# A change to a kernel

A Trainium2 kernel in Tile for eight cores. Each change is traced through the code before it is run; then its result is given, and at the end why.

## The inputs

From the reference program:

~~~python
kernel_name = 'mk_seq_postln_d1_jaxref_r8_02c4b4'
_drawn_inputs = setup_float32
def setup_float32(seed: int=0):
    np.random.seed(seed)
    _w = jnp.asarray
    def _L0_attn_setup():
        import jax, jax.numpy as jnp
        import numpy as np
        DIM = 128
        HEADS = 16
        DIM_HEAD = DIM // HEADS
        LATENT = DIM // 4
        SCALE = DIM_HEAD ** (-0.5)
        key = jax.random.key(0)
        ks = jax.random.split(key, 8)
        B, S = (2, 256)
        init = lambda k, shape, fan_in: jax.random.normal(k, shape, jnp.float32) * fan_in ** (-0.5)
        return {'x': jax.random.normal(ks[0], (B, S, DIM), jnp.float32), 'Wq': init(ks[1], (DIM, DIM), DIM), 'bq': jnp.zeros((DIM,), jnp.float32), 'Wl': init(ks[2], (DIM, LATENT), DIM), 'bl': jnp.zeros((LATENT,), jnp.float32), 'Wk': init(ks[3], (LATENT, DIM), LATENT), 'bk': jnp.zeros((DIM,), jnp.float32), 'Wv': init(ks[4], (LATENT, DIM), LATENT), 'bv': jnp.zeros((DIM,), jnp.float32), 'Wo': init(ks[5], (DIM, DIM), DIM), 'bo': jnp.zeros((DIM,), jnp.float32)}
    _L0_attn_in = _L0_attn_setup()
    def _L0_ffn_setup():
        import jax, jax.numpy as jnp
        import numpy as np
        B, L, H, E, FF, C = (4, 256, 128, 8, 512, 2)
        key = jax.random.key(0)
        ks = jax.random.split(key, 6)
        s = 0.02
        return {'x': jax.random.normal(ks[0], (B, L, H), dtype=jnp.float32), 'Wg': jax.random.normal(ks[1], (H, E), dtype=jnp.float32) * s, 'W1': jax.random.normal(ks[2], (E, H, FF), dtype=jnp.float32) * s, 'b1': jnp.zeros((E, FF), dtype=jnp.float32), 'W2': jax.random.normal(ks[3], (E, FF, H), dtype=jnp.float32) * s, 'b2': jnp.zeros((E, H), dtype=jnp.float32)}
    _L0_ffn_in = _L0_ffn_setup()
    _d = {'L0_attn_x': _L0_attn_in['x'], 'L0_attn_Wq': _L0_attn_in['Wq'], 'L0_attn_bq': _L0_attn_in['bq'], 'L0_attn_Wl': _L0_attn_in['Wl'], 'L0_attn_bl': _L0_attn_in['bl'], 'L0_attn_Wk': _L0_attn_in['Wk'], 'L0_attn_bk': _L0_attn_in['bk'], 'L0_attn_Wv': _L0_attn_in['Wv'], 'L0_attn_bv': _L0_attn_in['bv'], 'L0_attn_Wo': _L0_attn_in['Wo'], 'L0_attn_bo': _L0_attn_in['bo'], 'L0_ffn_Wg': _L0_ffn_in['Wg'], 'L0_ffn_W1': _L0_ffn_in['W1'], 'L0_ffn_b1': _L0_ffn_in['b1'], 'L0_ffn_W2': _L0_ffn_in['W2'], 'L0_ffn_b2': _L0_ffn_in['b2']}
    _x0 = _d['L0_attn_x']
    _d['L0_attn_x'] = jax.random.normal(jax.random.fold_in(jax.random.key(0), 1), (16, 256, 128), dtype=_x0.dtype)
    del _x0
    return _d
def setup_float32(seed=0):
    import zlib
    import numpy as np
    out = dict(_drawn_inputs(seed))
    spreads = {'L0_attn_bq': (0.0, 0.436),
     'L0_attn_bl': (0.0, 0.1),
     'L0_attn_bk': (0.0, 0.8),
     'L0_attn_bv': (0.0, 0.1),
     'L0_attn_bo': (0.0, 0.1),
     'L0_ffn_b1': (0.0, 0.427),
     'L0_ffn_b2': (0.0, 0.1)}
    factors = {}
    for name, (base, spread) in spreads.items():
        noise = np.random.default_rng([zlib.crc32(name.encode()), seed]).standard_normal(out[name].shape)
        drawn = base * np.exp(spread * noise) if base else spread * noise
        out[name] = jnp.asarray(drawn.astype(out[name].dtype))
    for name, factor in factors.items():
        out[name] = (out[name] * factor).astype(out[name].dtype)
    return out
def setup_inputs():
    return {k: jnp.asarray(v).astype(jnp.bfloat16) for k, v in setup_float32(0).items()}
~~~

## The kernel

This version passes the check below.

~~~python
import numpy as np
import ml_dtypes
import concourse.bass as bass
from concourse import mybir
from concourse.libnrt import CoreAddress, get_dma_mask_from_physical, logical_to_physical_core_id
BF16 = mybir.dt.bfloat16
FP16 = mybir.dt.float16
F32 = mybir.dt.float32
ALU = mybir.AluOpType
ACTF = mybir.ActivationFunctionType
AX = mybir.AxisListType
ET = mybir.EngineType
DIM = 128
NH = 16
DH = 8
LAT = 32
E = 8
FF = 512
K_SEL = 1024
EPS = 1e-5
SCALE = DH ** -0.5
NCAND = 16
SAFE = 72.0
NITER = 6
GROUPS = [list(range(8))]
def input_shard_spec():
    return {"L0_attn_x": (("core_a", "core_b", "hbm"), None, None)}
def _consts():
    p = np.arange(128)
    ident = np.eye(128, dtype=np.float32)
    heads = (p[:, None] // DH == p[None, :] // DH).astype(np.float32)
    cbf = heads.astype(ml_dtypes.bfloat16)
    cols = []
    c = p % NCAND
    offs = [2.0 * (c + 1) / 17.0 ** (i + 1) for i in range(NITER)] + [np.zeros(128)]
    cols.append(offs[0] - 1.0)
    for i in range(NITER):
        cols.append(offs[i + 1] - offs[i])
    for i in range(NITER):
        cols += [np.full(128, 2.0 / 17.0 ** (i + 1))] * NCAND
    cf = np.stack(cols, axis=1).astype(np.float32)
    cf = np.concatenate([cf, ident], axis=1).astype(np.float32)
    c16 = (p[:, None] % NCAND == np.arange(NCAND)[None, :]).astype(np.float16)
    return cbf, np.ascontiguousarray(cf), c16
def kernel(tc, ins, outs):
    nc = tc.nc
    out = outs[0]
    x_d = ins["L0_attn_x"]
    cbf_np, cf_np, c16_np = _consts()
    cbf_d = nc.inline_tensor(cbf_np, name="k_cbf")
    cf_d = nc.inline_tensor(cf_np, name="k_cf")
    c16_d = nc.inline_tensor(c16_np, name="k_c16")
    NCF = cf_np.shape[1]
    with tc.sbuf_pool(name="w", bufs=1) as wp, tc.sbuf_pool(name="work", bufs=4) as kp, \
            tc.psum_pool(name="small", bufs=1) as smp, tc.manual_schedule(engines={ET.PE, ET.Activation, ET.DVE, ET.Pool, ET.SP}):
        a2a_in = wp.tile([128, 512], F32, name="a2a_in")
        a2a_out = wp.tile([128, 512], F32, name="a2a_out")
        tau_all = wp.tile([128, 8, 1], F32, name="tau_all")
        o_mine = [wp.tile([128, 2, 128], BF16, name=f"o_mine{b}") for b in range(2)]
        o_all = [wp.tile([128, 8, 256], BF16, name=f"o_all{b}") for b in range(2)]
        with tc.collective(replica_groups=GROUPS, shared_outs=[a2a_out[:], tau_all[:], o_all[0][:], o_all[1][:]],
                           sems=5) as cc:
            s_tau, s_a2a, s_out = cc.sems[0], cc.sems[1:3], cc.sems[3:5]
            x_sb = wp.tile([128, 4, 128], BF16, name="x_sb")
            identt = wp.tile([128, 128], BF16, name="identt")
            ident = identt[:]
            heads = wp.tile([128, 128], BF16, name="heads")
            hm = wp.tile([128, NH], F32, name="hm")
            vmask = wp.tile([128, 4], F32, name="vmask")
            wl = wp.tile([128, 128], BF16, name="wl")
            wq = wp.tile([128, 128], BF16, name="wq")
            wk = wp.tile([128, 128], BF16, name="wk")
            wv = wp.tile([128, 128], BF16, name="wv")
            bl = wp.tile([128, 1], BF16, name="bl")
            bq = wp.tile([128, 1], BF16, name="bq")
            bo = wp.tile([128, 128], BF16, name="bo")
            wo = wp.tile([128, 128], BF16, name="wo")
            cf = wp.tile([128, NCF], F32, name="cf")
            m16 = wp.tile([128, NCAND], FP16, name="m16")
            wg = wp.tile([128, E], BF16, name="wg")
            wg0 = wp.tile([128, E], BF16, name="wg0")
            w1 = wp.tile([128, E, FF], BF16, name="w1")
            w10 = wp.tile([128, E, FF], BF16, name="w10")
            w2 = wp.tile([128, E, 4, 128], BF16, name="w2")
            b2z = wp.tile([128, 4, 128], BF16, name="b2z")
            dum = wp.tile([1, 8], F32, name="dum")
            onesb = wp.tile([128, 128], BF16, name="onesb")
            km = wp.tile([128, 2, 4, 256], BF16, name="km")
            nc.gpsimd.memset(identt[:], 0.0)
            nc.gpsimd.affine_select(out=identt[:], in_=identt[:], pattern=[[-1, 128]], compare_op=ALU.not_equal,
                                    fill=1.0, base=0, channel_multiplier=1)
            nc.vector.memset(onesb[:], 1.0)
            nc.vector.memset(dum[:], 0.0)
            nc.vector.memset(wl[:, LAT:128], 0.0)
            nc.vector.memset(bl[:], 0.0)
            nc.vector.memset(bl[LAT:LAT + 1, :], 1.0)
            nc.vector.memset(wk[:], 0.0)
            nc.vector.memset(wv[:], 0.0)
            nc.vector.memset(hm[:], 1.0)
            nc.vector.memset(km[:, 0], 0.0)
            def xload(eng, b):
                eng.dma_start(out=x_sb[:, 2 * b:2 * b + 2, :], in_=x_d[b].rearrange("(p i) d -> p i d", i=2))
            xload(nc.sync, 0)
            nc.scalar.dma_start(out=wl[:, 0:LAT], in_=ins["L0_attn_Wl"][:, :])
            nc.sync.dma_start(out=wq[:], in_=ins["L0_attn_Wq"][:, :])
            nc.scalar.dma_start(out=bl[0:LAT, :], in_=ins["L0_attn_bl"][:].unsqueeze(1))
            nc.sync.dma_start(out=wk[0:LAT, :], in_=ins["L0_attn_Wk"][:, :])
            nc.sync.dma_start(out=bq[:], in_=ins["L0_attn_bq"][:].unsqueeze(1))
            nc.gpsimd.dma_start(out=wk[LAT:LAT + 1, :], in_=ins["L0_attn_bk"][:].unsqueeze(0))
            xload(nc.sync, 1)
            nc.gpsimd.affine_select(out=hm[:], in_=hm[:], pattern=[[-DH, NH]], compare_op=ALU.is_ge,
                                    fill=0.0, base=0, channel_multiplier=1)
            nc.gpsimd.affine_select(out=hm[:], in_=hm[:], pattern=[[DH, NH]], compare_op=ALU.is_ge,
                                    fill=0.0, base=DH - 1, channel_multiplier=-1)
            nc.gpsimd.dma_start(out=wv[0:LAT, :], in_=ins["L0_attn_Wv"][:, :])
            nc.gpsimd.dma_start(out=wv[LAT:LAT + 1, :], in_=ins["L0_attn_bv"][:].unsqueeze(0))
            C0 = 0
            C1 = C0 + 1 + NITER
            C2 = C1 + NITER * NCAND
            identf = cf[:, C2:C2 + 128]
            nc.scalar.activation(dum[:], dum[:], ACTF.Exp)
            gbh = wp.tile([128, 128], BF16, name="gbh")
            gb = wp.tile([128, 4, E], F32, name="gb")
            mhalf = wp.tile([128, 4], F32, name="mhalf")
            half = wp.tile([128, 1], F32, name="half")
            latT = wp.tile([128, 512], BF16, name="latT")
            vaug = wp.tile([128, 4, NH, DH + 1], BF16, name="vaug")
            ht = wp.tile([128, 4, 128], BF16, name="ht")
            nc.vector.memset(vaug[:, :, :, DH:DH + 1], 1.0)
            nc.vector.memset(ht[:, :, 0:1], 1.0)
            nc.vector.memset(bo[:], 0.0)
            nc.vector.memset(gbh[:], 0.0)
            nc.gpsimd.memset(mhalf[:], -0.5)
            nc.gpsimd.memset(half[:], 0.5)
            nc.gpsimd.memset(km[:, 1], 0.0)
            nc.gpsimd.memset(b2z[:], 0.0)
            nc.gpsimd.memset(w10[0:1, :, :], 0.0)
            nc.sync.dma_start(out=wo[:], in_=ins["L0_attn_Wo"][:, :])
            nc.sync.dma_start(out=bo[0:1, :], in_=ins["L0_attn_bo"][:].unsqueeze(0))
            nc.sync.dma_start(out=cf[:], in_=cf_d[:, :])
            nc.sync.dma_start(out=heads[:], in_=cbf_d[:, :])
            nc.sync.dma_start(out=m16[:], in_=c16_d[:, :])
            nc.sync.dma_start(out=wg[:], in_=ins["L0_ffn_Wg"][:, :])
            nc.sync.dma_start(out=wg0[:], in_=ins["L0_ffn_Wg"][0:1, :].broadcast_to([128, E]))
            W1 = ins["L0_ffn_W1"]
            nc.sync.dma_start(out=w1[0:1, :, :], in_=ins["L0_ffn_b1"][:, :].unsqueeze(0))
            for g in range(2):
                es = slice(4 * g, 4 * g + 4)
                nc.sync.dma_start(out=w1[1:128, es, :], in_=W1[es, 1:128, :].rearrange("e h f -> h e f"))
                nc.sync.dma_start(out=w10[1:128, es, :],
                                  in_=W1[es, 0:1, :].rearrange("e h f -> h e f").broadcast_to([127, 4, FF]))
            for g in range(2):
                es = slice(4 * g, 4 * g + 4)
                nc.sync.dma_start(out=w2[:, es], in_=ins["L0_ffn_W2"][es].rearrange("e (c p) h -> p e c h", p=128))
            for t in range(4):
                nc.sync.dma_start(out=b2z[8 * t:8 * t + 8, t, :], in_=ins["L0_ffn_b2"][:, :])
            xT = wp.tile([128, 512], BF16, name="xT")
            qT = wp.tile([128, 512], BF16, name="qT")
            qm = wp.tile([128, 2, 4, 256], BF16, name="qm")
            hT = wp.tile([128, 4, 128], BF16, name="hT")
            def tok(b):
                return slice(b * 256, (b + 1) * 256)
            pools = {}
            def ps_pool(tag):
                return pools.get(tag, smp)
            def warm(n, tag):
                w_ps = ps_pool(tag).tile([128, 128], F32, name="w_ps", tag=tag)
                for _ in range(n):
                    nc.tensor.matmul(w_ps[:], lhsT=onesb[:], rhs=onesb[:], start=True, stop=True)
            def proj_x(b, tag):
                t_ps = smp.tile([128, 256], BF16, name="t_ps", tag=tag)
                for i in range(2):
                    nc.tensor.transpose(t_ps[:, i * 128:(i + 1) * 128], x_sb[:, 2 * b + i, :], ident)
                nc.vector.tensor_copy(xT[:, tok(b)], t_ps[:])
            def proj_lat(b, tag):
                lat_ps = smp.tile([128, 256], F32, name="lat_ps", tag=tag)
                nc.tensor.matmul(lat_ps[:], lhsT=wl[:], rhs=xT[:, tok(b)], start=True, stop=True)
                nc.vector.tensor_scalar(latT[:, tok(b)], lat_ps[:], bl[:], None, op0=ALU.add)
            def mul_q(b, dst):
                nc.tensor.matmul(dst, lhsT=wq[:], rhs=xT[:, tok(b)], start=True, stop=True)
            def proj_q(b, dst, eng):
                if eng is nc.scalar:
                    nc.scalar.activation(qT[:, tok(b)], dst, ACTF.Identity, bias=bq[:])
                else:
                    nc.vector.tensor_scalar(qT[:, tok(b)], dst, bq[:], None, op0=ALU.add)
            def proj_k(b, dst):
                nc.tensor.matmul(dst, lhsT=wk[:], rhs=latT[:, tok(b)], start=True, stop=True)
            def rows_k(b, src, r, eng):
                rows = slice(32 * r, 32 * r + 32)
                if eng is nc.scalar:
                    nc.scalar.copy(km[rows, b, r, :], src[rows, :])
                else:
                    nc.vector.tensor_copy(km[rows, b, r, :], src[rows, :])
            def mask_q(b, v):
                nc.vector.tensor_scalar(qm[:, b, v, :], qT[:, tok(b)], vmask[:, v:v + 1], None, op0=ALU.mult)
            def proj_v(b, tag):
                v_ps = smp.tile([128, 2, 128], F32, name="v_ps", tag=tag)
                for i in range(2):
                    t = 2 * b + i
                    nc.tensor.matmul(v_ps[:, i, :], lhsT=latT[:, t * 128:(t + 1) * 128], rhs=wv[:],
                                     start=True, stop=True)
                nc.vector.tensor_copy(vaug[:, 2 * b:2 * b + 2, :, 0:DH],
                                      v_ps[:].rearrange("p t (h d) -> p t h d", h=NH))
            UNITS = [(b, jb, rp, vp) for b in range(2) for rp in range(2) for vp in range(2) for jb in range(2)]
            s_tiles, p_tiles, pvs = {}, {}, {}
            def scores(g):
                b, jb, rp, vp = UNITS[g]
                s_ps = bigp.tile([128, 2, 2, 256], F32, name="s_ps", tag="bg")
                s_tiles[g] = s_ps
                for ri in range(2):
                    nc.tensor.matmul(s_ps[:, ri], lhsT=km[:, b, 2 * rp + ri, jb * 128:(jb + 1) * 128],
                                     rhs=qm[:, b, 2 * vp:2 * vp + 2, :], start=True, stop=True)
            def expo(g):
                pt = kp.tile([128, 2, 2, 256], BF16, name="pt")
                p_tiles[g] = pt
                nc.scalar.activation(pt[:], s_tiles.pop(g)[:], ACTF.Exp, scale=SCALE)
            def pvmul(g):
                b, jb, rp, vp = UNITS[g]
                blk = 2 * b + jb
                first = g % 8 == 0
                if first:
                    pvs[b] = smp.tile([128, 2, NH, DH + 1], F32, name="pv", tag="B" if b == 0 else "A")
                pv, pt = pvs[b], p_tiles.pop(g)
                for ri in range(2):
                    for vi in range(2):
                        h = 4 * (2 * rp + ri) + 2 * vp + vi
                        for ib in range(2):
                            nc.tensor.matmul(pv[:, ib, h, :], lhsT=pt[:, ri, vi, ib * 128:(ib + 1) * 128],
                                             rhs=vaug[:, blk, h, :], start=first, stop=(jb == 1),
                                             skip_group_check=True)
                            first = False
            ats, ys, mvs, rss, bnd_ps = {}, {}, {}, {}, {}
            at_all = wp.tile([128, 2, 2, 128], BF16, name="at_all")
            def att_norm(b, rp, n=1):
                pv, H2 = pvs[b], n * NH // 2
                hs = slice(rp * NH // 2, rp * NH // 2 + H2)
                rec = kp.tile([128, 2, H2], F32, name="rec")
                nc.vector.reciprocal(rec[:], pv[:, :, hs, DH])
                nc.vector.tensor_tensor(at_all[:, b].rearrange("p i (h d) -> p i h d", h=NH)[:, :, hs, :],
                                        pv[:, :, hs, 0:DH],
                                        rec[:].unsqueeze(3).broadcast_to([128, 2, H2, DH]), op=ALU.mult)
            def att_res(b, tag):
                yx = ps_pool(tag).tile([128, 272], F32, name="y_ps", tag=tag)
                bnd_ps[b] = yx
                y_ps = yx[:, 0:256].rearrange("p (i d) -> p i d", i=2)
                ys[b] = y_ps
                for i in range(2):
                    nc.tensor.matmul(y_ps[:, i, :], lhsT=ident, rhs=x_sb[:, 2 * b + i, :], start=(i == 0), stop=False,
                                     skip_group_check=True)
                    nc.tensor.matmul(y_ps[:, i, :], lhsT=onesb[:], rhs=bo[:], start=False, stop=False,
                                     skip_group_check=True)
            def att_T(b, tag):
                aT_ps = ps_pool(tag).tile([128, 2, 128], BF16, name="aT_ps", tag=tag)
                for i in range(2):
                    nc.tensor.transpose(aT_ps[:, i, :], at_all[:, b, i, :], ident)
                aT = kp.tile([128, 2, 128], BF16, name="aT")
                nc.vector.tensor_copy(aT[:], aT_ps[:])
                ats[b] = aT
            def att_out(b):
                aT = ats.pop(b)
                for i in range(2):
                    nc.tensor.matmul(ys[b][:, i, :], lhsT=aT[:, i, :], rhs=wo[:], start=False, stop=True,
                                     skip_group_check=True)
            def ln_stats(src, key):
                st = kp.tile([128, 2, 6], F32, name="st")
                mv = kp.tile([128, 2, 2], F32, name="mv")
                for i in range(2):
                    nc.vector.bn_stats(st[:, i, :], src[:, i, :])
                for i in range(2):
                    nc.vector.bn_aggr(mv[:, i, :], st[:, i, :])
                ve = kp.tile([128, 2], F32, name="ve")
                nc.vector.tensor_scalar(ve[:], mv[:, :, 1], EPS, None, op0=ALU.add)
                rs = kp.tile([128, 2], F32, name="rs")
                nc.gpsimd.tensor_tensor(rs[:], ve[:], mhalf[:, 0:2], op=ALU.pow)
                mvs[key], rss[key] = mv, rs
            def att_ht(b):
                for i in range(2):
                    nc.vector.tensor_scalar(ht[:, 2 * b + i, 1:128], ys[b][:, i, 1:128], mvs[b][:, i, 0:1],
                                            rss[b][:, i:i + 1], op0=ALU.subtract, op1=ALU.mult)
            h0 = wp.tile([128, 4], BF16, name="h0")
            def att_h0(b):
                for i in range(2):
                    nc.vector.tensor_scalar(h0[:, 2 * b + i:2 * b + i + 1], ys[b][:, i, 0:1], mvs[b][:, i, 0:1],
                                            rss[b][:, i:i + 1], op0=ALU.subtract, op1=ALU.mult)
            def put_h0(b):
                nc.gpsimd.tensor_copy(ht[:, 2 * b:2 * b + 2, 0], h0[:, 2 * b:2 * b + 2])
            def ht_T(b, tag):
                hT_ps = ps_pool(tag).tile([128, 2, 128], BF16, name="hT_ps", tag=tag)
                for i in range(2):
                    nc.tensor.transpose(hT_ps[:, i, :], ht[:, 2 * b + i, :], ident)
                nc.vector.tensor_copy(hT[:, 2 * b:2 * b + 2, :], hT_ps[:])
            hTf = hT[:].rearrange("p t k -> p (t k)")
            def logits(b, tag):
                l_ps = ps_pool(tag).tile([128, 256], F32, name="l_ps", tag=tag)
                nc.tensor.matmul(l_ps[:], lhsT=wgr[:].rearrange("p e c -> p (e c)"), rhs=hTf[:, tok(b)],
                                 start=True, stop=True)
                nc.vector.tensor_copy(a2a_in[:, tok(b)], l_ps[:])
            lt = wp.tile([128, 4, E], F32, name="lt")
            lts = {}
            def logits_T(t):
                if t == 0:
                    lts[0] = smp.tile([128, 4, E], F32, name="lt_ps", tag="B")
                nc.tensor.matmul(lts[0][:, t, :], lhsT=a2a_in[:, t * 128:(t + 1) * 128],
                                 rhs=identf.rearrange("p (e c) -> p e c", c=NCAND)[:, :, 0],
                                 start=True, stop=True)
                if t == 3:
                    nc.vector.tensor_copy(lt[:], lts[0][:])
            wgp = wp.tile([128, E], BF16, name="wgp")
            wgr = wp.tile([128, E, NCAND], BF16, name="wgr")
            w1p = wp.tile([128, E, FF], BF16, name="w1p")
            sq = wp.tile([128, E], BF16, name="sq")
            bnd2 = wp.tile([128, 1], F32, name="bnd2")
            bnd = wp.tile([128, 1], F32, name="bnd")
            off = wp.tile([128, 1 + NITER], F32, name="off")
            stp = wp.tile([128, NITER, NCAND + 1], F32, name="stp")
            def prep_gate():
                nc.vector.tensor_sub(wgp[:], wg[:], wg0[:])
                nc.vector.tensor_copy(wgr[:], wgp[:].unsqueeze(2).broadcast_to([128, E, NCAND]))
                nc.vector.tensor_mul(sq[:], wg[:], wg[:])
            def prep_norm():
                nrm = bnd_ps[0][:, 264:264 + E]
                nc.tensor.matmul(nrm, lhsT=onesb[:], rhs=sq[:], start=False, stop=True, skip_group_check=True)
                nc.vector.tensor_reduce(bnd2[:], nrm, axis=AX.X, op=ALU.max)
                nc.vector.tensor_scalar(bnd2[:], bnd2[:], 128.0 * 1.05, 1e-12, op0=ALU.mult, op1=ALU.add)
                nc.gpsimd.tensor_tensor(bnd[:], bnd2[:], half[:], op=ALU.pow)
            def prep_steps():
                nc.vector.tensor_scalar(off[:], cf[:, C0:C1], bnd[:], None, op0=ALU.mult)
                nc.vector.tensor_scalar(stp[:, :, 0:NCAND], cf[:, C1:C2].rearrange("p (i c) -> p i c", c=NCAND),
                                        bnd[:], None, op0=ALU.mult)
            def prep_w1(e):
                nc.gpsimd.tensor_sub(w1p[:, e, :], w1[:, e, :], w10[:, e, :])
            FU = [(b, e) for b in range(2) for e in range(E)]
            u_tiles, h_tiles, y2s = {}, {}, {}
            ysb = wp.tile([128, E, 4, 128], BF16, name="ysb")
            def ffn1(f, half_):
                b, e = FU[f]
                if half_ == 0:
                    u_tiles[f] = fp.tile([128, 4, 256], F32, name="u_ps", tag="u")
                for c in (2 * half_, 2 * half_ + 1):
                    nc.tensor.matmul(u_tiles[f][:, c, :], lhsT=w1p[:, e, c * 128:(c + 1) * 128], rhs=hTf[:, tok(b)],
                                     start=True, stop=True)
            def gelu(f):
                hid = kp.tile([128, 4, 256], BF16, name="hid")
                h_tiles[f] = hid
                nc.scalar.activation(hid[:], u_tiles.pop(f)[:], ACTF.Gelu)
            def ffn2(f, i):
                b, e = FU[f]
                if i == 0:
                    y2s[f] = fp.tile([128, 2, 128], F32, name="y2", tag="y2")
                hid = h_tiles[f]
                for c in range(4):
                    nc.tensor.matmul(y2s[f][:, i, :], lhsT=hid[:, c, i * 128:(i + 1) * 128], rhs=w2[:, e, c, :],
                                     start=(c == 0), stop=(c == 3))
            def ffn_ev(f):
                b, e = FU[f]
                y2 = y2s.pop(f)
                if f in GATED - GATED_ACT:
                    for i in range(2):
                        nc.vector.tensor_scalar(ysb[:, e, 2 * b + i, :], y2[:, i, :], gb[:, 2 * b + i, e:e + 1],
                                                None, op0=ALU.mult)
                elif f in GATED:
                    for i in range(2):
                        nc.scalar.activation(ysb[:, e, 2 * b + i, :], y2[:, i, :], ACTF.Copy,
                                             scale=gb[:, 2 * b + i, e:e + 1])
                elif f % 4 == 3:
                    nc.scalar.copy(ysb[:, e, 2 * b:2 * b + 2, :], y2[:])
                else:
                    nc.vector.tensor_copy(ysb[:, e, 2 * b:2 * b + 2, :], y2[:])
            cmp = wp.tile([128, 512], FP16, name="cmp")
            srch = {"cand": off[:, 0:1]}
            def send_logits(b):
                inc = cc.remote_dma_broadcast_einops(a2a_out[:, tok(b)], a2a_in[:, tok(b)], remote_sem=s_a2a[b],
                                                     rearrange="R (S c) f -> S (R c) f")
                cc.wait_inc(s_a2a[b], inc, acquire=[a2a_out[:, tok(b)]])
            def search_init():
                n_ps = smp.tile([128, NCAND + 1], F32, name="n_ps", tag="A")
                nc.vector.memset(n_ps[:, NCAND:NCAND + 1], 1e9)
                srch["n"] = n_ps
            def search_first(b):
                if b == 0:
                    srch["cnt2"] = kp.tile([128, 2], FP16, name="cnt2")
                with nc.allow_low_precision(reason="counts up to 512 are exact in fp16"):
                    nc.vector.tensor_scalar(cmp[:, tok(b)], a2a_out[:, tok(b)], srch["cand"], 0.0, op0=ALU.is_ge,
                                            op1=ALU.add, accum_out=srch["cnt2"][:, b:b + 1])
                if b == 0:
                    nc.vector.tensor_add(stp[:, 0, NCAND:NCAND + 1], srch["cand"], off[:, 1:2])
            def search_count(it):
                cnt = kp.tile([128, 1], FP16, name="cnt")
                with nc.allow_low_precision(reason="counts up to 512 are exact in fp16"):
                    nc.vector.tensor_scalar(cmp[:], a2a_out[:], srch["cand"], 0.0, op0=ALU.is_ge, op1=ALU.add,
                                            accum_out=cnt[:])
                srch["cnt"] = cnt
                nc.vector.tensor_add(stp[:, it, NCAND:NCAND + 1], srch["cand"], off[:, it + 1:it + 2])
            def search_sum(it):
                parts = [srch["cnt2"][:, 0:1], srch["cnt2"][:, 1:2]] if it == 0 else [srch["cnt"][:]]
                for k, c in enumerate(parts):
                    nc.tensor.matmul(srch["n"][:, 0:NCAND], lhsT=c.broadcast_to([128, 128]), rhs=m16[:],
                                     start=(k == 0), stop=(k == len(parts) - 1))
            def search_update(it):
                ge = kp.tile([128, NCAND + 1], F32, name="ge")
                cand = kp.tile([128, 1], F32, name="cand")
                nc.vector.scalar_tensor_tensor(ge[:], srch["n"][:], float(K_SEL) - 0.5, stp[:, it, :],
                                               op0=ALU.is_ge, op1=ALU.mult, accum_out=cand[:])
                srch["cand"] = cand[:]
            def search_send():
                inc = cc.remote_dma_broadcast_einops(tau_all[:], srch["cand"], remote_sem=s_tau,
                                                     repeat="R p f -> S p R f")
                cc.wait_inc(s_tau, inc, acquire=[tau_all[:]])
            sg = wp.tile([128, 4, E], F32, name="sg")
            gT = wp.tile([128, 128], BF16, name="gT")
            zs = {}
            def gate_sig():
                nc.scalar.activation(sg[:], lt[:], ACTF.Tanh, scale=0.5)
                nc.vector.tensor_scalar(sg[:], sg[:], 0.5, 0.5, op0=ALU.mult, op1=ALU.add)
            def gates():
                gm = wp.tile([128, 4, E], F32, name="gm")
                nc.vector.tensor_tensor(gm[:], lt[:], tau_all[:].rearrange("p r f -> p (r f)").unsqueeze(1).broadcast_to([128, 4, E]), op=ALU.is_ge)
                nc.vector.tensor_tensor(gb[:], gm[:], sg[:], op=ALU.mult)
                nc.gpsimd.tensor_copy(gbh[:, 0:32].rearrange("p (t e) -> p t e", e=E), gb[:])
            def gates_T():
                gT_ps = smp.tile([128, 128], BF16, name="gT_ps", tag="A")
                nc.tensor.transpose(gT_ps[:], gbh[:], ident)
                nc.vector.tensor_copy(gT[:], gT_ps[:])
            dgs = {}
            def diag(t, e, eng):
                dg = dgp.tile([128, 128], BF16, name="dg", tag=f"dg{t}_{e}")
                dgs[t, e] = dg
                if eng == "v":
                    nc.vector.tensor_scalar(dg[:], ident, gb[:, t, e:e + 1], None, op0=ALU.mult)
                elif eng == "p":
                    nc.gpsimd.tensor_scalar(dg[:], ident, gb[:, t, e:e + 1], 1.0, op0=ALU.mult, op1=ALU.mult)
                else:
                    nc.scalar.activation(dg[:], ident, ACTF.Copy, scale=gb[:, t, e:e + 1])
            def comb_start(b, tag):
                z_ps = smp.tile([128, 2, 128], F32, name="z_ps", tag=tag)
                zs[b] = z_ps
                for i in range(2):
                    t = 2 * b + i
                    nc.tensor.matmul(z_ps[:, i, :], lhsT=ident, rhs=ht[:, t, :], start=(i == 0), stop=False,
                                     skip_group_check=True)
                    nc.tensor.matmul(z_ps[:, i, :], lhsT=gT[:], rhs=b2z[:, t, :], start=False, stop=False,
                                     skip_group_check=True)
            def comb(b, i, e, last):
                t = 2 * b + i
                lhsT = ident if 8 * b + e in GATED else dgs[t, e][:]
                nc.tensor.matmul(zs[b][:, i, :], lhsT=lhsT, rhs=ysb[:, e, t, :], start=False, stop=last,
                                 skip_group_check=True)
            nbs = {}
            def final_bias(b):
                nm = kp.tile([128, 2], F32, name="nm")
                nc.vector.tensor_scalar(nm[:], mvs[2 + b][:, :, 0], -1.0, None, op0=ALU.mult)
                nb = kp.tile([128, 2], F32, name="nb")
                nc.gpsimd.tensor_tensor(nb[:], nm[:], rss[2 + b][:], op=ALU.mult)
                nbs[b] = nb
            def final(b, i, on_act):
                z, mv, rs = zs[b], mvs[2 + b], rss[2 + b]
                if on_act:
                    nc.scalar.activation(o_mine[b][:, i, :], z[:, i, :], ACTF.Identity, scale=rs[:, i:i + 1],
                                         bias=nbs[b][:, i:i + 1])
                else:
                    nc.vector.tensor_scalar(o_mine[b][:, i, :], z[:, i, :], mv[:, i, 0:1], rs[:, i:i + 1],
                                            op0=ALU.subtract, op1=ALU.mult)
            def phys(arm, r):
                return logical_to_physical_core_id(arm.logical - arm.logical % 8 + r, arm.node_id_4)
            def deliver(b):
                ov = out[:, :, :].rearrange("(r b) (p i) d -> b p r (i d)", r=8, b=2, i=2)[b]
                mine = o_mine[b][:].rearrange("p t h -> p (t h)")
                engines = [ET.Pool, ET.SP] if b == 0 else [ET.Pool, ET.SP, ET.Activation]
                for arm in tc.SwitchCoreId(engines, n=512):
                    me = arm.logical % 8
                    if me == 0:
                        inc = sum(get_dma_mask_from_physical(phys(arm, r), phys(arm, 0)).bit_count()
                                  for r in range(1, 8))
                        if b == 0:
                            nc.sync.dma_start(out=ov[:, 0], in_=mine)
                            cc.wait_inc(s_out[b], inc, acquire=[o_all[b][:]])
                            nc.sync.dma_start(out=ov[:, 1:8], in_=o_all[b][:, 1:8])
                        else:
                            nc.scalar.dma_start(out=ov[:, 0], in_=mine)
                            cc.wait_inc(s_out[b], inc, acquire=[o_all[b][:]])
                            nc.sync.dma_start(out=ov[:, 1:5], in_=o_all[b][:, 1:5])
                            nc.scalar.dma_start(out=ov[:, 5:8], in_=o_all[b][:, 5:8])
                    else:
                        to = CoreAddress.from_physical(phys(arm, 0))
                        cc.remote_dma(o_all[b][:, me, :], mine, remote_sem=s_out[b], pid=to.pnc, routing_id=to.rid,
                                      dma_engine_mask=get_dma_mask_from_physical(phys(arm, me), phys(arm, 0)))
            mk = wp.tile([128, 2], F32, name="mk")
            flag = wp.tile([1, 1], mybir.dt.int32, name="flag")
            def k_max(b, src):
                nc.vector.tensor_reduce(mk[:, b:b + 1], src, axis=AX.X, op=ALU.max, apply_absolute_value=True)
            prod = wp.tile([128, 1], BF16, name="prod")
            overs = wp.tile([128, 1], BF16, name="overs")
            def bound_prod():
                mq = wp.tile([128, 1], F32, name="mq")
                nc.vector.tensor_reduce(mq[:], qT[:], axis=AX.X, op=ALU.max, apply_absolute_value=True)
                nc.vector.scalar_tensor_tensor(prod[:], mk[:, 0:1], mk[:, 1:2], mq[:], op0=ALU.max, op1=ALU.mult)
            def bound_heads():
                hs = bnd_ps[0][:, 256:257]
                nc.tensor.matmul(hs, lhsT=heads[:], rhs=prod[:], start=False, stop=True, skip_group_check=True)
                nc.vector.tensor_scalar(overs[:], hs, SAFE / SCALE, None, op0=ALU.is_gt)
            def bound_flag():
                n_over = bnd_ps[0][0:1, 258:259]
                nc.tensor.matmul(n_over, lhsT=overs[:], rhs=onesb[:, 0:1], start=False, stop=True,
                                 skip_group_check=True)
                nc.vector.tensor_copy(flag[:], n_over)
            def attention_max():
                with tc.For_i(0, 2, 1) as b, tc.For_i(0, 2, 1) as i, tc.For_i(0, 4, 1) as r:
                    s_ps = bigp.tile([128, 4, 256], F32, name="sx_ps", tag="bg")
                    for v in range(4):
                        nc.tensor.matmul(s_ps[:, v, :],
                                         lhsT=qm[:].rearrange("p b v t -> p (b v t)")[
                                             :, bass.ds(b * 1024 + i * 128 + v * 256, 128)],
                                         rhs=km[:].rearrange("p b r t -> p (b r t)")[
                                             :, bass.ds(b * 1024 + r * 256, 256)], start=True, stop=True)
                    nm = xp.tile([128, 4], F32, name="nm")
                    nc.vector.tensor_reduce(nm[:], s_ps[:], axis=AX.X, op=ALU.max)
                    nc.vector.tensor_scalar(nm[:], nm[:], -SCALE, None, op0=ALU.mult)
                    px = xp.tile([128, 4, 256], BF16, name="px")
                    for v in range(4):
                        nc.scalar.activation(px[:, v, :], s_ps[:, v, :], ACTF.Exp, scale=SCALE, bias=nm[:, v:v + 1])
                    t_ps = bigp.tile([128, 8, 128], BF16, name="tx_ps", tag="bg")
                    for k in range(8):
                        nc.tensor.transpose(t_ps[:, k, :], px[:, k // 2, (k % 2) * 128:(k % 2 + 1) * 128], ident)
                    pT = xp.tile([128, 8, 128], BF16, name="pT")
                    nc.vector.tensor_copy(pT[:], t_ps[:])
                    o_ps = bigp.tile([128, 4, DH + 1], F32, name="ox_ps", tag="bg")
                    D1 = DH + 1
                    for k in range(8):
                        nc.tensor.matmul(o_ps[:, k // 2, :], lhsT=pT[:, k, :],
                                         rhs=vaug[:].rearrange("p t h d -> p (t h d)")[
                                             :, bass.ds(b * (2 * NH * D1) + r * (4 * D1)
                                                        + ((k % 2) * NH + k // 2) * D1, D1)],
                                         start=(k % 2 == 0), stop=(k % 2 == 1))
                    nc.vector.tensor_copy(
                        pvs[1][:].rearrange("p i h d -> p (i h d)")[
                            :, bass.ds(i * (NH * D1) + r * (4 * D1), 4 * D1)].rearrange("p (h d) -> p h d", d=D1),
                        o_ps[:])
                    rx = xp.tile([128, 4], F32, name="rx")
                    nc.vector.reciprocal(rx[:], o_ps[:, :, DH])
                    nc.vector.tensor_tensor(
                        at_all[:].rearrange("p b i f -> p (b i f)")[
                            :, bass.ds(b * 256 + i * 128 + r * 32, 32)].rearrange("p (h d) -> p h d", d=DH),
                        o_ps[:, :, 0:DH], rx[:].unsqueeze(2).broadcast_to([128, 4, DH]), op=ALU.mult)
            with tc.psum_pool(name="big", bufs=3) as bigp:
                pools["bg"] = bigp
                warm(16, "B")
                proj_x(0, "A")
                q0 = bigp.tile([128, 256], F32, name="q0", tag="bg")
                k0 = bigp.tile([128, 256], F32, name="k0", tag="bg")
                warm(4, "B")
                proj_lat(0, "A")
                nc.vector.tensor_reduce(vmask[:], hm[:].rearrange("p (r v) -> p v r", v=4), axis=AX.X, op=ALU.add)
                mul_q(0, q0[:])
                proj_q(0, q0[:], nc.scalar)
                warm(4, "B")
                proj_k(0, k0[:])
                rows_k(0, k0, 0, nc.scalar)
                rows_k(0, k0, 1, nc.scalar)
                mask_q(0, 0)
                mask_q(0, 1)
                warm(7, "B")
                scores(0)
                scores(1)
                rows_k(0, k0, 2, nc.vector)
                rows_k(0, k0, 3, nc.vector)
                mask_q(0, 2)
                mask_q(0, 3)
                k_max(0, k0[:])
                proj_v(0, "A")
                proj_x(1, "B")
                qk1 = {}
                def side(g):
                    if g == 0:
                        proj_lat(1, "A")
                    elif g == 1:
                        t = smp.tile([128, 2, 256], F32, name="qk1", tag="A")
                        qk1["k"] = t[:, 1, :]
                        mul_q(1, t[:, 0, :])
                        proj_k(1, t[:, 1, :])
                        proj_q(1, t[:, 0, :], nc.vector)
                        for v in range(2):
                            mask_q(1, v)
                        for r in range(2):
                            rows_k(1, t[:, 1, :], r, nc.vector)
                    elif g == 2:
                        for r in range(2, 4):
                            rows_k(1, qk1["k"], r, nc.vector)
                        k_max(1, qk1["k"])
                        for v in range(2, 4):
                            mask_q(1, v)
                    elif g == 5:
                        proj_v(1, "A")
                        bound_prod()
                        prep_w1(0)
                        prep_w1(1)
                        prep_w1(2)
                    elif g == 6:
                        prep_gate()
                    elif g == 7:
                        att_norm(0, 0, 2)
                    elif g == 8:
                        att_T(0, "B")
                    elif g == 9:
                        att_res(0, "B")
                        att_out(0)
                        bound_heads()
                        ln_stats(ys[0], 0)
                    elif g == 10:
                        prep_norm()
                        bound_flag()
                        prep_w1(3)
                    elif g == 11:
                        att_norm(1, 0)
                        att_ht(0)
                        att_h0(0)
                        prep_steps()
                        prep_w1(4)
                    elif g == 13:
                        warm(4, "bg")
                        ht_T(0, "bg")
                    elif g == 14:
                        warm(8, "bg")
                    elif g == 15:
                        att_res(1, "B")
                for g in range(16):
                    expo(g)
                    if g + 2 < 16:
                        scores(g + 2)
                    pvmul(g)
                    side(g)
                    if g == 13:
                        over = nc.values_load(flag[:], engines=[ET.PE, ET.Activation, ET.DVE, ET.Pool, ET.SP])
                with tc.sbuf_pool(name="xp", bufs=2) as xp:
                    with tc.If(over != 0, preferred_fallthrough_block=False):
                        attention_max()
                        att_T(0, "bg")
                        att_res(0, "bg")
                        att_out(0)
                        ln_stats(ys[0], 0)
                        att_ht(0)
                        att_h0(0)
                        ht_T(0, "bg")
            with tc.psum_pool(name="ffn", bufs=2, reuse_waits="tile") as fp, tc.sbuf_pool(name="dgp", bufs=1) as dgp:
                nc.scalar.activation(dum[:], dum[:], ACTF.Gelu)
                GATED = {13, 14, 15}
                GATED_ACT = {13, 14, 15}
                ev = []
                def at(t, fn, *a):
                    ev.append((t, len(ev), fn, a))
                T0, TF = 3.3, 1.07
                at(-1, att_norm, 1, 1)
                at(0.8, att_T, 1, "A")
                at(0.9, ffn1, 0, 0)
                at(1.1, ffn1, 0, 1)
                at(1.5, att_out, 1)
                at(1.6, ffn1, 1, 0)
                at(1.8, ffn1, 1, 1)
                at(1.6, ln_stats, ys, 1)
                at(2.1, logits, 0, "A")
                at(3.0, send_logits, 0)
                at(3.3, att_ht, 1)
                at(4.7, ht_T, 1, "A")
                at(5.2, logits, 1, "A")
                at(5.5, send_logits, 1)
                at(5.55, search_first, 0)
                at(3.31, att_h0, 1)
                at(5.45, put_h0, 0)
                at(5.45, put_h0, 1)
                at(5.51, search_init)
                at(2.1, prep_w1, 5)
                at(2.2, prep_w1, 6)
                at(2.3, prep_w1, 7)
                for t in range(4):
                    at(8.6 + 1.5 * t, logits_T, t)
                at(14.2, gate_sig)
                TS, TI = 7.75, 1.5
                at(TS, search_first, 1)
                for it in range(NITER):
                    if it:
                        at(TS + TI * it, search_count, it)
                    at(TS + TI * it + .74, search_sum, it)
                    at(TS + TI * it + 1.15, search_update, it)
                TE = TS + TI * NITER
                at(TE, search_send)
                TG = TE + 1.2
                at(TG, gates)
                for f in range(16):
                    base = T0 + TF * f
                    at(base - 1.0, gelu, f)
                    if f + 2 < 16:
                        at(base, ffn1, f + 2, 0)
                        at(base + .26, ffn1, f + 2, 1)
                    at(base + .53, ffn2, f, 0)
                    at(base + .79, ffn2, f, 1)
                    at(base + (1.4 if f % 4 == 3 or f in GATED_ACT else 1.1), ffn_ev, f)
                def diags(b, e0, e1, engs):
                    k = 0
                    for e in range(e0, e1):
                        if 8 * b + e in GATED:
                            continue
                        for i in range(2):
                            diag(2 * b + i, e, engs[k % len(engs)])
                            k += 1
                def combine(b, e, last=False):
                    for i in range(2):
                        comb(b, i, e, last)
                at(TG + .3, diags, 0, 0, 1, "v")
                at(TG + .31, diags, 0, 1, 8, "vpv")
                at(TG + .4, gates_T)
                TC = T0 + TF * 15 + .7
                at(TC, comb_start, 0, "A")
                for k, e in enumerate(range(8)):
                    at(TC + .1 * k, combine, 0, e, k == 7)
                TZ = TC + 1
                at(TC, diags, 1, 0, 3, "vp")
                at(TC + .6, diags, 1, 3, 5, "aapa")
                at(TZ, ln_stats, zs, 0)
                at(TZ, final_bias, 0)
                at(TZ, comb_start, 1, "B")
                for k, e in enumerate([0, 1, 5, 6, 2, 3, 4, 7]):
                    at(TZ + .1 + .05 * k, combine, 1, e, k == 7)
                at(TZ + .9, final, 0, 0, True)
                at(TZ + 1.05, final, 0, 1, True)
                at(TZ + 1.1, deliver, 0)
                at(TZ + 1.2, ln_stats, zs, 1)
                at(TZ + 1.3, final_bias, 1)
                at(TZ + 2.3, final, 1, 0, False)
                at(TZ + 2.3, final, 1, 1, True)
                ev.sort(key=lambda q: (q[0], q[1]))
                for _, _, fn, a in ev:
                    if fn is ln_stats:
                        a = (a[0][a[1]], a[1] + (2 if a[0] is zs else 0))
                    fn(*a)
                deliver(1)
~~~

## The check

Each version is built for the chip and then run in the instruction-level simulator with its race detector on. The run must end, and the outputs must be finite and agree with the reference within bounds. A version can fail by a data race, a semaphore race, a deadlock, NaN or inf, wrong values, a read of memory that it has not written, or a refusal by the build. The simulator fills memory that was never written with NaN and refuses most reads of bytes that still belong to an earlier tile. Tile gives a tile its slot at its first write; tiles of one tag take their slots in the order in which the code first writes them, while other ready work may be reordered; a deadlock over slots is found when the kernel is built.

## Change 1, to the kernel above

~~~diff
--- before.py
+++ after.py
@@ -32,7 +32,7 @@
     cbf = heads.astype(ml_dtypes.bfloat16)
     cols = []
     c = p % NCAND
-    offs = [2.0 * (c + 1) / 17.0 ** (i + 1) for i in range(NITER)] + [np.zeros(128)]
+    offs = [2.0 * (c + 1) / 17.0 ** (i + 1) for i in range(NITER)] + [np.full(128, -(2.0 ** -20))]
     cols.append(offs[0] - 1.0)
     for i in range(NITER):
         cols.append(offs[i + 1] - offs[i])
@@ -268,9 +268,9 @@
                     nc.vector.bn_stats(st[:, i, :], src[:, i, :])
                 for i in range(2):
                     nc.vector.bn_aggr(mv[:, i, :], st[:, i, :])
+                rs = kp.tile([128, 2], F32, name="rs")
                 ve = kp.tile([128, 2], F32, name="ve")
                 nc.vector.tensor_scalar(ve[:], mv[:, :, 1], EPS, None, op0=ALU.add)
-                rs = kp.tile([128, 2], F32, name="rs")
                 nc.gpsimd.tensor_tensor(rs[:], ve[:], mhalf[:, 0:2], op=ALU.pow)
                 mvs[key], rss[key] = mv, rs
             def att_ht(b):
@@ -297,13 +297,12 @@
                 nc.vector.tensor_copy(a2a_in[:, tok(b)], l_ps[:])
             lt = wp.tile([128, 4, E], F32, name="lt")
             lts = {}
-            def logits_T(t):
-                if t == 0:
+            def logits_T(b):
+                if b == 0:
                     lts[0] = smp.tile([128, 4, E], F32, name="lt_ps", tag="B")
-                nc.tensor.matmul(lts[0][:, t, :], lhsT=a2a_in[:, t * 128:(t + 1) * 128],
-                                 rhs=identf.rearrange("p (e c) -> p e c", c=NCAND)[:, :, 0],
-                                 start=True, stop=True)
-                if t == 3:
+                for t in (2 * b, 2 * b + 1):
+                    nc.tensor.matmul(lts[0][:, t, :], lhsT=hT[:, t, :], rhs=wgp[:], start=True, stop=True)
+                if b == 1:
                     nc.vector.tensor_copy(lt[:], lts[0][:])
             wgp = wp.tile([128, E], BF16, name="wgp")
             wgr = wp.tile([128, E, NCAND], BF16, name="wgr")
@@ -354,15 +353,11 @@
             def ffn_ev(f):
                 b, e = FU[f]
                 y2 = y2s.pop(f)
-                if f in GATED - GATED_ACT:
-                    for i in range(2):
-                        nc.vector.tensor_scalar(ysb[:, e, 2 * b + i, :], y2[:, i, :], gb[:, 2 * b + i, e:e + 1],
-                                                None, op0=ALU.mult)
-                elif f in GATED:
+                if f in GATED:
                     for i in range(2):
                         nc.scalar.activation(ysb[:, e, 2 * b + i, :], y2[:, i, :], ACTF.Copy,
                                              scale=gb[:, 2 * b + i, e:e + 1])
-                elif f % 4 == 3:
+                elif f in EV_ACT:
                     nc.scalar.copy(ysb[:, e, 2 * b:2 * b + 2, :], y2[:])
                 else:
                     nc.vector.tensor_copy(ysb[:, e, 2 * b:2 * b + 2, :], y2[:])
@@ -435,10 +430,11 @@
                 z_ps = smp.tile([128, 2, 128], F32, name="z_ps", tag=tag)
                 zs[b] = z_ps
                 for i in range(2):
-                    t = 2 * b + i
-                    nc.tensor.matmul(z_ps[:, i, :], lhsT=ident, rhs=ht[:, t, :], start=(i == 0), stop=False,
+                    nc.tensor.matmul(z_ps[:, i, :], lhsT=ident, rhs=ht[:, 2 * b + i, :], start=(i == 0), stop=False,
                                      skip_group_check=True)
-                    nc.tensor.matmul(z_ps[:, i, :], lhsT=gT[:], rhs=b2z[:, t, :], start=False, stop=False,
+            def comb_bias(b):
+                for i in range(2):
+                    nc.tensor.matmul(zs[b][:, i, :], lhsT=gT[:], rhs=b2z[:, 2 * b + i, :], start=False, stop=False,
                                      skip_group_check=True)
             def comb(b, i, e, last):
                 t = 2 * b + i
@@ -616,10 +612,10 @@
                         prep_steps()
                         prep_w1(4)
                     elif g == 13:
-                        warm(4, "bg")
+                        warm(6, "bg")
                         ht_T(0, "bg")
                     elif g == 14:
-                        warm(8, "bg")
+                        warm(4, "bg")
                     elif g == 15:
                         att_res(1, "B")
                 for g in range(16):
@@ -643,11 +639,11 @@
             with tc.psum_pool(name="ffn", bufs=2, reuse_waits="tile") as fp, tc.sbuf_pool(name="dgp", bufs=1) as dgp:
                 nc.scalar.activation(dum[:], dum[:], ACTF.Gelu)
                 GATED = {13, 14, 15}
-                GATED_ACT = {13, 14, 15}
+                EV_ACT = {3, 7, 11, 12, 13, 14, 15}
                 ev = []
                 def at(t, fn, *a):
                     ev.append((t, len(ev), fn, a))
-                T0, TF = 3.3, 1.07
+                T0, TF = 3.3, 1.08
                 at(-1, att_norm, 1, 1)
                 at(0.8, att_T, 1, "A")
                 at(0.9, ffn1, 0, 0)
@@ -662,7 +658,7 @@
                 at(4.7, ht_T, 1, "A")
                 at(5.2, logits, 1, "A")
                 at(5.5, send_logits, 1)
-                at(5.55, search_first, 0)
+                at(5.45, search_first, 0)
                 at(3.31, att_h0, 1)
                 at(5.45, put_h0, 0)
                 at(5.45, put_h0, 1)
@@ -670,8 +666,8 @@
                 at(2.1, prep_w1, 5)
                 at(2.2, prep_w1, 6)
                 at(2.3, prep_w1, 7)
-                for t in range(4):
-                    at(8.6 + 1.5 * t, logits_T, t)
+                at(9.5, logits_T, 0)
+                at(11.0, logits_T, 1)
                 at(14.2, gate_sig)
                 TS, TI = 7.75, 1.5
                 at(TS, search_first, 1)
@@ -692,7 +688,7 @@
                         at(base + .26, ffn1, f + 2, 1)
                     at(base + .53, ffn2, f, 0)
                     at(base + .79, ffn2, f, 1)
-                    at(base + (1.4 if f % 4 == 3 or f in GATED_ACT else 1.1), ffn_ev, f)
+                    at(base + (1.4 if f in EV_ACT else 1.6 if f == 0 else 1.1), ffn_ev, f)
                 def diags(b, e0, e1, engs):
                     k = 0
                     for e in range(e0, e1):
@@ -704,20 +700,23 @@
                 def combine(b, e, last=False):
                     for i in range(2):
                         comb(b, i, e, last)
-                at(TG + .3, diags, 0, 0, 1, "v")
-                at(TG + .31, diags, 0, 1, 8, "vpv")
-                at(TG + .4, gates_T)
-                TC = T0 + TF * 15 + .7
-                at(TC, comb_start, 0, "A")
+                at(TG + .3, diags, 0, 0, 3, "vpv")
+                at(TG + .35, gates_T)
+                at(TG + .4, diags, 0, 3, 8, "vpv")
+                TC = T0 + TF * 15 + .5
+                at(TG, comb_start, 1, "B")
+                at(TG + .1, comb_start, 0, "A")
                 for k, e in enumerate(range(8)):
                     at(TC + .1 * k, combine, 0, e, k == 7)
+                at(TC + .25, comb_bias, 0)
                 TZ = TC + 1
-                at(TC, diags, 1, 0, 3, "vp")
-                at(TC + .6, diags, 1, 3, 5, "aapa")
+                at(TC, diags, 1, 0, 3, "vpvpvv")
+                at(TC + .5, diags, 1, 3, 4, "ap")
                 at(TZ, ln_stats, zs, 0)
                 at(TZ, final_bias, 0)
-                at(TZ, comb_start, 1, "B")
-                for k, e in enumerate([0, 1, 5, 6, 2, 3, 4, 7]):
+                at(TZ, comb_bias, 1)
+                at(TZ + .05, diags, 1, 4, 5, "a")
+                for k, e in enumerate([0, 1, 5, 6, 2, 3, 7, 4]):
                     at(TZ + .1 + .05 * k, combine, 1, e, k == 7)
                 at(TZ + .9, final, 0, 0, True)
                 at(TZ + 1.05, final, 0, 1, True)
~~~

### Trace

1. The diff in order.
- `offs` ends in -(2^-20) instead of zero. This alters the column of `cf` that feeds `off[:, 6]`; the shape is kept.
- In `ln_stats`, `rs = kp.tile(...)` is requested before `ve`. The tags "rs" and "ve" are separate.
- `logits_T` takes b instead of t. It reads `hT` and `wgp` instead of `a2a_in` and `identf`, and writes `lt_ps` on tag "B".
- `ffn_ev` drops the vector gated branch and uses `EV_ACT`.
- `comb_start` loses its bias matmuls; a new `comb_bias` reads `gT` and `b2z` into `zs[b]`.
- The `warm` counts become 6 and 4 on tag "bg".
- `EV_ACT` is a new set that adds 12, and TF becomes 1.08.
- `search_first(0)` moves to 5.45, and `logits_T` runs at 9.5 and 11.0.
- `ffn_ev` times change, with 1.6 for f == 0.
- The tail: `diags`, `gates_T`, both `comb_start` calls, `comb_bias` and the combine order are re-timed. This concerns PSUM tags "A" and "B".

2. The threshold offset. `search_update` sums `ge * stp`; column 16 holds `cand + off[it+1]`. Does the extra -2^-20 leave the lanes unequal? In trip 0 each lane goes from L + offs[0] to a base plus offs[1]. In trip 3 it moves to the next offs in the same way. In trip 5 the base gains offs[6], the same constant on all 128 lanes, so tau is the lower end minus bnd·2^-20, about 9.5e-7·bnd. The last step is 2/17^6 = 8.3e-8. Only a logit inside that sliver could be wrongly admitted. The sliver also covers a rounding difference between the two logit paths, so it reads as slack rather than damage.

3. `rs` before `ve`. Slots are taken at first write, and the tags differ. The writes are still `ve` on DVE and then `rs` on Pool. Nothing moves.

4. `logits_T(b)`. The matmul `lhsT=hT[:, t, :], rhs=wgp[:]` contracts 128 features, giving [128 tokens, 8], which fits `lts[0][:, t, :]`. Both operands are BF16 in SBUF and the output is F32 in PSUM, which is legal. Is `hT` the right data? Its row 0 is the ones column, because `put_h0` comes at 5.45, after `ht_T(1)` at 4.7. `wgp` has row 0 equal to wg0 - wg0 = 0, so the ones contribute nothing, as in `logits`. `wgp` is written in `prep_gate` at g == 6. Both b calls precede `gate_sig` at 14.2. `a2a_in` simply has fewer readers.

5. Evacuation by `EV_ACT`. For f = 0: base 3.3, evacuation at 4.9, while `y2` (bufs=2) is next needed at f = 2, at 5.46 + .53 = 5.99. For f = 12: evacuation at 16.26 + 1.4 = 17.66, and f = 14 needs the slot at 18.95. For f = 13: base 17.34, evacuation at 18.74, after `gates` at TG. With TE = 7.75 + 9 = 16.75, TG is 17.95, so `gb` is written first. For f = 15: evacuation at 20.9. These slots rotate.

6. `search_first(0)` at 5.45. It follows `send_logits(0)` at 3.0 with its `wait_inc` acquire, and `logits(1)` at 5.2 is already issued ahead of it on DVE. The peers' halves do not depend on this instruction, so no cross-core cycle is visible here.

7. The diagonals. TC = 3.3 + 16.2 + .5 = 20.0 and TZ = 21.0. `dgs` for b = 0 are made at 18.25 and 18.35. For b = 1, e = 0..2 come at 20.0, e = 3 at 20.5, and e = 4 at 21.05. `combine(1, 4)` is last, at 21.45. Experts 5, 6 and 7 of b = 1 use `ident`. Every dictionary entry exists before its read.

8. Tag "B". Its sequence here is `att_res(1)`, then `lt_ps` at 9.5 with its copy at 11.0, then `comb_start(1, "B")` at 17.95. The last access of `lt_ps` is the copy to `lt`, which is earlier. That slot passes on.

9. Tag "A". Its users after `logits(1)` are `n_ps` (5.51, last read in `search_update(5)` at 7.75 + 7.5 + 1.15 = 16.4), then two more. These are `comb_start(0, "A")` at TG + .1 = 18.05 and `gates_T` at TG + .35 = 18.30, which holds `gT_ps = smp.tile([128, 128], BF16, name="gT_ps", tag="A")`. In the version before, `gates_T` was at 18.35 and `comb_start(0)` at 20.05, so `gT_ps` took the slot first and gave it back. Now `z_ps` of b = 0 is written first. Can both be live at once? `smp` is `bufs=1`, so tag "A" has a single slot.

10. When does `z_ps` leave it? Its accessors include `comb` up to 20.7, `comb_bias(0)` at 20.25, `ln_stats(zs, 0)` at 21.0, and `final(0, ...)` at 21.9 and 22.05. The release comes after all of them. `comb_bias(0)` issues `lhsT=gT[:]`, and `gT` is written only by `nc.vector.tensor_copy(gT[:], gT_ps[:])`. That copy needs the transpose into `gT_ps`, and the transpose needs the slot that `z_ps` holds.

11. The loop is therefore: the `gT_ps` transpose waits for the release of `z_ps[0]`; that release waits for `comb_bias(0)`; `comb_bias(0)` waits for `gT`; `gT` waits for the `gT_ps` transpose. On PE the order is fixed too: with `manual_schedule` listing ET.PE, the transpose at 18.30 stands ahead of `comb_bias` at 20.25 and ahead of all of `combine(0)`. Could the slot be spared by another bank? `fp` takes 2×2 banks for `u` and 2×1 for `y2`, and tags "A" and "B" take one each: all 8 of the banks that the Trainium skill's PSUM page gives. The tag has one buffer in any case. Nothing breaks the cycle.

12. The remaining places. `comb_bias(1)` at 21.0 accumulates into "B" with start=False, ahead of its last combine, and its columns were opened by `comb_start(1)`. `start=(i == 0)` clears the bank once only, so the second half overwrites, as the PSUM page's rule on `first_mm` has it. The `warm` counts only write scratch that no one reads.

13. Weighing. The tail re-timing places the first write of `z_ps[0]` ahead of `gT_ps` on the single slot of tag "A", while finishing `z_ps[0]` needs `gT`. This holds on every schedule, since tiles of one tag are first written in code order. It should be met when the kernel is built, before any value exists. The threshold slack is far smaller a concern. The forecast is a slot deadlock.

Verdict before the run: it deadlocks (chance of passing: 3 in 100).

### Result

The version deadlocked.

~~~text
concourse.bass_interp.DeadlockException: Deadlock detected!
Tile gT_ps_1087 (needed by I-1088, InstMatmult from kernel.py::417) is waiting for a slot of tag 'A' of pool 'small' (bufs=1); all of that tag's slots are held by z_ps_1068.
If the tiles on a line above must be live at the same time, raise bufs= for their tag or give some of them another tag.
Core 0, ins I-1089, InstTensorCopy from kernel.py::418 deadlocked waiting for instruction I-1088, InstMatmult from kernel.py::417 to complete in instruction I-1089
Core 0, ins I-1091, InstTensorScalarPtr from kernel.py::424 deadlocked waiting for instruction I-1089, InstTensorCopy from kernel.py::418 to start in instruction I-1091
Core 0, ins I-1095, InstTensorScalarPtr from kernel.py::424 deadlocked waiting for instruction I-1091, InstTensorScalarPtr from kernel.py::424 to start in instruction I-1095
Core 0, ins I-1097, InstTensorScalarPtr from kernel.py::424 deadlocked waiting for instruction I-1095, InstTensorScalarPtr from kernel.py::424 to start in instruction I-1097
Core 0, ins I-1115, InstMatmult from kernel.py::351 deadlocked waiting for instruction I-1088, InstMatmult from kernel.py::417 to start in instruction I-1115
Core 0, ins I-1116, InstMatmult from concourse/k
~~~

## Trying a fix

Steps 9 to 11 of the trace found it: z_ps_1068 holds the one slot of tag 'A' in pool 'small', so gT_ps_1087, needed by I-1088, cannot start. The copy I-1089 waits behind it. A repair must write gT_ps before z_ps; moving comb_start(0) alone keeps the re-timed gates_T.

~~~diff
--- before.py
+++ after.py
@@ -706,5 +706,5 @@
                 TC = T0 + TF * 15 + .5
                 at(TG, comb_start, 1, "B")
-                at(TG + .1, comb_start, 0, "A")
+                at(TG + .38, comb_start, 0, "A")
                 for k, e in enumerate(range(8)):
                     at(TC + .1 * k, combine, 0, e, k == 7)
~~~

At TG + .35 gT_ps follows n_ps, and the copy to gT needs nothing from z_ps[0]. At TG + .38 z_ps[0] takes the slot, still before the combines at TC and comb_bias(0) at TC + .25. Tag A keeps one buffer and space is unchanged. On PE the start matmuls now wait for that copy, which depends on no later PE work. What remains is a hidden fault in the new logit path or threshold slack, which looks small. Chance of passing: 90 in 100.

The patched version passed the check.

The run confirms that the slot deadlock is gone and that no second fault showed; the patched version was not run on a chip. The patch cures the fault. It gives up `comb_start(0)` running ahead of `gates_T`. "A repair must write gT_ps before z_ps" is too strict for b = 0: with `gT_ps` on tag "B" and `comb_start(1)` after it, `z_ps` for b = 0 could stay first. No run tested that.

## Why change 1 failed

The deciding rule stands under the check: tiles of one tag are first written in the order of the code. With one buffer, the earlier tile's last use then may not depend on the later tile. In the passing kernel `gates_T` at 18.35 came before `comb_start(0)` at 20.05, and that order protected the `gT` matmuls, which at that time stood inside `comb_start`.

On a chip. The build stops while the instructions are being ordered, so no program exists and nothing reaches a chip.

The trace in hindsight. Steps 9 to 11 decided it and hold: the recounted times, the single slot of tag "A" and the read of `gT` in `comb_bias(0)` give the tile pair that the message names. The patched version keeps every other edit of change 1 and passed the check. In the simulator that covers the -2^-20 offset of step 2, the `hT`/`wgp` logits of step 4, the earlier `search_first(0)` of step 6, and the diagonals, tag "B" order and accumulation of steps 7, 8 and 12. Step 11's fixed PE order leans on `manual_schedule`; the slot cycle does not need it.

To carry over. When a re-timing moves the first write of a tile on a one-buffer tag, list the tag's first writes in code order and check that the earlier tile's last use does not wait for the later tile, either through data or because it stands behind that tile's first write in an engine's fixed order.
